# A change to a kernel

A Trainium2 kernel in raw Bass. Each change is traced through the code before it is run; then its result is given, and at the end why.

## The inputs

The reference program's inputs, by name, type and shape:

~~~text
x: float32 [2, 256, 128]
ctx_1024: float32 [2, 512, 128]
mask_BxSxS2_bk1: bool [2, 256, 512]
L0_attn_ln1_g: float32 [128]
L0_attn_ln1_b: float32 [128]
L0_attn_ln_g: float32 [128]
L0_attn_ln_b: float32 [128]
L0_attn_w1_w: float32 [128, 128]
L0_attn_w1_b: float32 [128]
L0_attn_v1_w: float32 [128, 128]
L0_attn_v1_b: float32 [128]
L0_attn_w2_w: float32 [128, 128]
L0_attn_w2_b: float32 [128]
L0_attn_conv_w: float32 [128, 1, 3]
L0_attn_dt_w: float32 [128, 128]
L0_attn_dt_b: float32 [128]
L0_attn_Bp_w: float32 [128, 16]
L0_attn_Bp_b: float32 [16]
L0_attn_Cp_w: float32 [128, 16]
L0_attn_Cp_b: float32 [16]
L0_attn_A_log: float32 [128, 16]
L0_attn_D_p: float32 [128]
L0_attn_ln2_g: float32 [128]
L0_attn_ln2_b: float32 [128]
L0_attn_ff1_w: float32 [128, 384]
L0_attn_ff1_b: float32 [384]
L0_attn_ff2_w: float32 [384, 128]
L0_attn_ff2_b: float32 [128]
L0_xattn_cos: float32 [512, 32]
L0_xattn_sin: float32 [512, 32]
L0_xattn_ln_lat_g: float32 [128]
L0_xattn_ln_lat_b: float32 [128]
L0_xattn_ln_ctx_g: float32 [128]
L0_xattn_ln_ctx_b: float32 [128]
L0_xattn_Wq: float32 [128, 1024]
L0_xattn_Wkv: float32 [128, 2048]
L0_xattn_Wo: float32 [1024, 128]
L0_xattn_bo: float32 [128]
L0_ffn_router_w: float32 [8, 128]
L0_ffn_expert_w1: float32 [8, 512, 128]
L0_ffn_expert_w2: float32 [8, 128, 512]
L1_attn_Wd_q_w: float32 [128, 64]
L1_attn_Wd_q_b: float32 [64]
L1_attn_Wu_q_w: float32 [64, 128]
L1_attn_Wu_q_b: float32 [128]
L1_attn_Wq_r_w: float32 [64, 128]
L1_attn_Wq_r_b: float32 [128]
L1_attn_Wk_r_w: float32 [128, 128]
L1_attn_Wk_r_b: float32 [128]
L1_attn_Wd_kv_w: float32 [128, 64]
L1_attn_Wd_kv_b: float32 [64]
L1_attn_Wu_k_w: float32 [64, 128]
L1_attn_Wu_k_b: float32 [128]
L1_attn_Wu_v_w: float32 [64, 128]
L1_attn_Wu_v_b: float32 [128]
L1_attn_Wo_w: float32 [128, 128]
L1_attn_Wo_b: float32 [128]
L1_xattn_Wq: float32 [128, 16, 8]
L1_xattn_bq: float32 [16, 8]
L1_xattn_Wk: float32 [128, 16, 8]
L1_xattn_bk: float32 [16, 8]
L1_xattn_Wv: float32 [128, 16, 8]
L1_xattn_bv: float32 [16, 8]
L1_xattn_Wo: float32 [16, 8, 128]
L1_xattn_bo: float32 [128]
L1_ffn_gate_w: float32 [32, 128]
L1_ffn_e_bias: float32 [32]
L1_ffn_up_w: float32 [32, 64, 128]
L1_ffn_down_w: float32 [32, 128, 64]
L1_ffn_shared_up_w: float32 [256, 128]
L1_ffn_shared_down_w: float32 [128, 256]
~~~

## The kernel

This version passes the check below. Parts that the changes do not touch are left out, as marked.

~~~python
from contextlib import ExitStack
import numpy as np
from concourse import mybir
P = 128
D = 128
B, T = 2, 256
N = B * T
NJ = N // P
CS = 512
NC_TILES = B * CS // P
STATE = 16
GD = P // STATE
NG = D // GD
H = 16
# ... lines 15 to 44 left out
def program(nc, a, out):
# ... lines 46 to 48 left out
    with ctx:
# ... lines 50 to 116 left out
        xT = sb("xT", [P, N])
# ... lines 118 to 215 left out
        S = {k: sem(k) for k in (
# ... lines 217 to 219 left out
            "spread_d", "spread_x", "dA_done", "dBx_done", "scan_done", "hC_done", "y_ps",
# ... lines 221 to 225 left out
            "dn0_acc", "stored",
            "cdown_ps", "cdown_done", "qk_ps", "qk_done", "va_ps", "va_done",
            "kx_ps", "kx_done", "vx_ps", "vx_done", "mask_done",
            "g1_ps", "g1_exp", "cmb_done", "cmbT_ps", "cms_done", "up1_ps", "relu_done", "cb_ps",
            "h1_done", "sq_done", "y1_ps", "ones",
            "scratch", "x_stack", "x_zero0", "x_zero1", "fours_pool", "fours_dve", "fours_act", "nm_ps", "ones_col", "sel_k", "a_k_parts",
            "x_k_parts")}
        for L in "ax":
            for k in ("q_parts", "spread_ps", "spread", "smax_ps",
                      "redmax", "mT_ps", "nm_done", "nm_stack0", "nm_stack1", "s_ps", "e_exp",
                      "e_used", "o_sb",
                      "oT_ps", "o_norm", "aT_ps", "aT_done", "y_ps"):
                S[f"{L}_{k}"] = sem(f"{L}_{k}")
        def tiles_of(name):
            return NC_TILES if name == "ctx" else NJ // B if name in HALVES else NJ
        def normed_tiles(name, j=None):
            tiles = [tiles_of(n) for n in NORMS[:NORMS.index(name) + 1]]
            return sum(tiles) if j is None else sum(tiles[:-1]) + j + 1
        def own(eng, chain):
            count = [0]
            def link(ins, beside=None):
                count[0] += 1
                at = count[0]
                ins.then_inc(chain, 1)
                if beside:
                    beside()
                eng.wait_ge(chain, at)
            return link
        ORDER = ([(0, 0), (0, 1), (1, 0), (1, 1), (2, 0), (3, 0), (2, 1), (3, 1)]
                 + [(q, i) for i in (2, 3) for q in range(4)])
        QUADS = ([(0, 0, 1), (0, 0, 2), (0, 1, 1), (0, 1, 2), (1, 0, 1), (0, 2, 1), (1, 1, 1), (1, 2, 1)]
                 + [(0, 2, 2)] + [(1, i, 2) for i in range(PARTS)]
                 + [(kind, i, q) for q in (3, 0) for kind in range(2) for i in range(PARTS)])
        QUAD_SEMS = {1: ("second_quads", 1), 2: ("late_quads", 1), 3: ("second_quads", 2), 0: ("late_quads", 2)}
# ... lines 260 to 266 stand in the diff
        def heads_of(L, k):
            b, i = divmod(k, H // GROUP[L])
            return b, GROUP[L] * i
        def row_steps(L):
            return 2 * GROUP[L] * KEYS[L] // 512
        def row_of(L, m):
            k, i = divmod(m, row_steps(L))
            b, h = heads_of(L, k)
            return b, i % 2, h + i // 2 * (512 // KEYS[L])
        def first_slots(L):
            slots = []
            for m in range(AHEAD[L]):
# ... lines 279 to 285 stand in the diff
            slots, m, last = [], AHEAD[L], groups(L)
            k = sum(kind == "max" for kind, _ in first_slots(L))
            for n in range(B * (H // 4) * KEYS[L] // P):
                ready = k < last and (k + 1) * row_steps(L) <= m
                if L == "a" and ready:
                    slots.append((n, ("max", k)))
                rate = 3 if not ready and (L == "x" or n < 2) else 2
                for i in range(m, min(m + rate, last * row_steps(L))):
                    slots.append((n, ("row", i)))
# ... lines 295 to 300 stand in the diff
            first = first_slots(L)
            cycle = FIRST_BANKS[L]
            banks = [cycle[i % len(cycle)] for i in range(len(first))]
            if L == "x":
                banks[-2:] = [6, 7]
            return ([(None, s, bank) for s, bank in zip(first, banks)]
                    + [(n, s, 6 + i % 2) for i, (n, s) in enumerate(later_slots(L))])
        def first_banks(L):
            return [(s, bank) for n, s, bank in placed_slots(L) if n is None]
        def slots_beside(L, n):
            return [(s, bank) for at, s, bank in placed_slots(L) if at == n]
        def before_in_bank(L, slot):
            placed = placed_slots(L)
            at = [s for _, s, _ in placed].index(slot)
            same = [s for n, s, bank in placed[:at] if bank == placed[at][2]]
            return same[-1] if same else None
        UP1 = (2, 3, 0, 1)
        FF_BANKS = (0, 3, 5)
        K_FIRST = 9
        def key_banks(n):
            return ((6, 7), (6, 7), (4, 3), (1, 2), (6, 7), (4, 3), (6, 7), (5, 2))[n] if n < 8 else (7, 6)
        NU = (SH + C1) // 2
        def hidden(b, u):
            return hsh[:, b, :] if u == 0 else hh[:, b, u - 1, :]
        UNITS = [(x, None) for x in range(E0 // 2)] + [(x, b) for b in range(B) for x in range(E0 // 2, E0)]
        NU0, WHOLE = len(UNITS), E0 // 2
        def tiles0(k):
            b = UNITS[k][1]
            return range(NJ) if b is None else range(2 * b, 2 * b + 2)
        def cols0(k):
            b = UNITS[k][1]
            return slice(0, N) if b is None else slice(b * T, (b + 1) * T)
        def ups0(k):
            return F0 * k if k <= WHOLE else F0 * WHOLE + F0 // 2 * (k - WHOLE)
        def up_bank0(k, c):
            return (F0 * k + c) % 3 if k < WHOLE else (1, 0)[c]
        def hidden0(k, c):
            return eh0[:, k % 2, c, :] if k < WHOLE else eh0_half[:, k % 2, c, :]
        def down_bank0(k):
            return 5 + k % 2 if k < WHOLE else (5, 2)[k % 2]
        def pair(bank, i):
            return ps[:, bank, i * T:(i + 1) * T]
        FRONT = ({"xT": pair(4, 0), "cdown": pair(4, 1), "kr": pair(6, 0), "ks": pair(6, 1),
                  "ku": pair(3, 0), "qr": pair(7, 0), "qs": pair(7, 1), "qu": pair(4, 0)},
                 {"xT": pair(5, 0), "cdown": pair(5, 1), "kr": pair(0, 0), "ks": pair(0, 1),
                  "ku": pair(7, 0), "qr": pair(6, 0), "qs": pair(6, 1), "qu": pair(5, 0)})
        def spread_bank(n):
            return (6, 3)[n % 2] if n < H // 2 else (3, 6)[n % 2]
        NM0 = {"a": 0, "x": groups("a")}
        def half(t, b):
            return t[:, b * NJ // B:(b + 1) * NJ // B, :].rearrange("p j d -> p (j d)")
# ... lines 352 to 359 stand in the diff
            at = k * T if CHAIN_BANKS[L][b] == (7, 7) else 0
            return ps[:, CHAIN_BANKS[L][b][k], at:at + T]
# ... lines 362 to 370 stand in the diff
            sp.wait_ge(S[f"x_zero{half}"], 2 - half)
            for c in range(PARTS * PARTS):
                sp.dma_start(ks["x"][DH * c:DH * c + DH, heads, :],
                             scr_kx[P // 2 * half:P // 2 * half + P // 2, c // PARTS, :]
                             .rearrange("(h d) t -> d h t", d=DH)).then_inc(S["x_stack"], 16)
            sp.dma_start(ks["x"][STACK:ROWS, heads, :], ones_rows[:, heads, :]
                         ).then_inc(S["x_stack"], 16)
        @block.sync
        def _(sp):
            sp.dma_start(x[:], a["x"]).then_inc(ld["x"], 16)
            sp.dma_start(rowv[:], a["rowv"].partition_broadcast(P)).then_inc(ld["rowv"], 16)
            sp.dma_start(vec[:], a["vec"]).then_inc(ld["vec"], 16)
            sp.dma_start(ident[:], a["ident"]).then_inc(ld["ident"], 16)
            sp.dma_start(w_mix[:], a["w_mix"]).then_inc(ld["mix"], 16)
            sp.dma_start(sel_g[:], a["sel_g"]).then_inc(ld["sel"], 16)
            sp.dma_start(sel_y[:], a["sel_y"]).then_inc(ld["sel"], 16)
            sp.dma_start(cx[:], a["cx"]).then_inc(ld["cx"], 16)
            sp.dma_start(w_ff[:], a["w_ff"]).then_inc(ld["ff"], 16)
            sp.dma_start(w_x1[:], a["w_x1"]).then_inc(ld["x1"], 16)
            sp.dma_start(rope0[:], a["rope0"]).then_inc(ld["rope0"], 16)
            sp.dma_start(w_x0[:], a["w_x0"]).then_inc(ld["x0"], 16)
            sp.dma_start(neg_i[:], a["neg_i"]).then_inc(ld["mask"], 16)
            sp.dma_start(w_r0[:], a["w_r0"]).then_inc(ld["e0"], 16)
            sp.dma_start(w_a1[:], a["w_a1"]).then_inc(ld["a1"], 16)
            sp.dma_start(w_u1[:], a["w_u1"]).then_inc(ld["a1"], 16)
            sp.dma_start(rope1[:], a["rope1"]).then_inc(ld["a1"], 16)
            sp.dma_start(w_g1[:], a["w_g1"]).then_inc(ld["e1"], 16)
            sp.dma_start(w_sh[:], a["w_sh"]).then_inc(ld["e1"], 16)
            sp.dma_start(eb[:], a["eb"].partition_broadcast(P)).then_inc(ld["e1"], 16)
            for kind, i, q in QUADS:
                name, turn = QUAD_SEMS[q]
                if turn == 2:
                    sp.wait_ge(S[name], 16 * 2 * PARTS)
# ... lines 404 to 448 left out
        def _(pool):
# ... lines 450 to 557 left out
            def minus_parts(L, k):
                m, done = k % 2, S[f"{L}_nm_done"]
                src, parts = nm[0:GROUP[L], m, :], nmp[0:GROUP[L], m, :, :]
# ... lines 561 to 563 left out
                nc.gpsimd.tensor_copy(parts[:, 0, :], src).then_inc(done, 1)
                pool.wait_ge(done, PARTS * k + 1)
                link(nc.gpsimd.tensor_tensor(src, src, parts[:, 0, :], ALU.subtract))
                nc.gpsimd.tensor_copy(parts[:, 1, :], src).then_inc(done, 1)
                pool.wait_ge(done, PARTS * k + 2)
                nc.gpsimd.tensor_tensor(parts[:, 2, :], src, parts[:, 1, :], ALU.subtract
# ... lines 570 to 611 left out
        def _(act):
            link = own(act, act_own)
            def to_cols(dst, bank, ready, done, scale=None, bias=None, n=1):
                act.wait_ge(S[ready], n)
# ... lines 616 to 627 left out
            to_cols(xT[:], 0, "xT_ps", "xT_done", v("ln_g"), v("ln_b"), 1)
# ... lines 629 to 659 left out
            def evac0(c, kind):
# ... lines 661 to 666 left out
                elif kind in ("v0", "v1"):
# ... lines 668 to 684 left out
            to_cols(xT[:], 0, "xT_ps", "xT_done", v("ln2_g"), v("ln2_b"), 2)
# ... lines 686 to 690 left out
            to_cols(xT[:], 0, "xT_ps", "xT_done", v("lat_g"), v("lat_b"), 3)
# ... lines 692 to 709 left out
            to_cols(xT[:], 0, "xT_ps", "xT_done", n=4)
# ... lines 711 to 721 left out
            def front_cols(b):
                act.wait_ge(S["xT_ps"], 5 + b)
                nc.scalar.activation(xT[:, b * T:(b + 1) * T], FRONT[b]["xT"], ACT.Copy
# ... lines 725 to 748 left out
                nc.scalar.activation(ex1[:, n % 3, :].rearrange("p (r n) -> p r n", r=2),
                                     ps[:, 2 * (n % 2):2 * (n % 2) + 2, :], ACT.Exp, scale=scale
                                     ).then_inc(S[f"{L}_e_exp"], 1)
            def attend_a():
                def spread(n):
                    kind, b, f = SPREADS[n]
                    act.wait_ge(S["a_spread_ps"], n + 1)
                    bank = spread_bank(n)
                    four = ps[:, bank:bank + 2, :].rearrange("p a (h t) -> p (a h) t", h=2)
                    if kind == "q":
                        ins = nc.scalar.activation(qs[:, b, 4 * f:4 * f + 4, :], four, ACT.Copy)
                    else:
                        ins = nc.scalar.activation(ks["a"][:, 4 * f:4 * f + 4, b * T:(b + 1) * T], four,
                                                   ACT.Identity, bias=ones_col[:])
                    ins.then_inc(S["a_spread"], 1)
                act.wait_ge(S["ones_col"], 1)
                gather_four(0)
                for n in range(6):
                    spread(n)
                front_cols(1)
                spread(6)
                spread(7)
                front_latent(1)
                minus_max("a", 0, dict(first_banks("a"))["max", 0])
                set_table(ACT.Exp)
                gather_four(1)
                for n in range(8, 16):
                    spread(n)
                minus_max("a", 1, dict(first_banks("a"))["max", 1])
                for n in range(B * (H // 4) * KEYS["a"] // P):
                    exp_late("a", n)
                    for (kind, i), bank in slots_beside("a", n - 1) if n else ():
                        if kind == "max":
# ... lines 782 to 788 stand in the diff
                act.wait_ge(S["x_spread_ps"], n + 1)
                nc.scalar.activation(qs[:, b, h:h + 2, :],
                                     ps[:, bank, :].rearrange("p (h t) -> p h t", h=2), ACT.Copy
                                     ).then_inc(S["x_spread"], 1)
            def minus_max(L, k, bank):
                act.wait_ge(S[f"{L}_mT_ps"], k + 1)
                if k >= 2:
                    act.wait_ge(S[f"{L}_nm_done"], PARTS * (k - 1))
                nc.scalar.activation(nm[0:GROUP[L], k % 2, :], ps[0:GROUP[L], bank, 0:T], ACT.Copy,
                                     scale=-1.0).then_inc(S["nm_ps"], 1)
            def attend_x():
                for n in spreads_x(-1):
                    spread_x(n, 4 + n % 2)
                for (kind, i), bank in slots_beside("x", None):
                    if kind == "max":
                        minus_max("x", i, bank)
                        continue
                    for n in spreads_x(i):
                        spread_x(n, 4 + n % 2)
                    if i == SECOND["xT"]:
                        half_cols("a", 1)
                for n in range(B * (H // 4) * KEYS["x"] // P):
                    exp_late("x", n)
# ... lines 812 to 817 stand in the diff
                        half_cols("x", 0)
                    if n == BESIDE["x"]["router"] + 1:
                        gate_exp(0)
            def attended_cols(L, b):
                act.wait_ge(S[f"{L}_aT_ps"], b + 1)
                nc.scalar.activation(aoT1[:, b * T:(b + 1) * T], chain(L, b, 0), ACT.Copy
                                     ).then_inc(S[f"{L}_aT_done"], 1)
            def half_cols(L, b):
                act.wait_ge(S["xT_ps"], 7 + 2 * "ax".index(L) + b)
                nc.scalar.activation(xT[:, b * T:(b + 1) * T], chain(L, b, 0), ACT.Copy
                                     ).then_inc(S["xT_done"], 1)
            def gate_exp(b):
                act.wait_ge(S["g1_ps"], b + 1)
                nc.scalar.activation(lg1[:, 0, 2 * b:2 * b + 2],
                                     chain("x", b, 1)[:, 0:2 * E1].rearrange("p (j e) -> p j e", j=2),
                                     ACT.Exp, scale=-1.0).then_inc(S["g1_exp"], 1)
            def relu(b, u):
                i = NU * b + u
                act.wait_ge(S["up1_ps"], i + 1)
                nc.scalar.activation(rl[:, i % 4, :], ps[:, UP1[i % 4], :], ACT.Relu
                                     ).then_inc(S["relu_done"], 1)
            def square(b, u):
                i = NU * b + u
                act.wait_ge(S["relu_done"], i + 1)
                nc.scalar.activation(hidden(b, u), rl[:, i % 4, :], ACT.Square
                                     ).then_inc(S["sq_done"], 1)
            attend_a()
            attend_x()
            for u in range(NU):
                relu(0, u)
                if u == 0:
                    attended_cols("x", 1)
                if u == XT_AFTER:
                    half_cols("x", 1)
# ... lines 852 to 860 left out
        def _(dve):
# ... lines 862 to 886 left out
            def split(src, parts, rest, done, before=0, op=None, by=None):
                if op is None:
                    nc.vector.tensor_copy(parts[0], src).then_inc(done, 1)
                    dve.wait_ge(done, before + 1)
                    link(nc.vector.tensor_tensor(rest, src, parts[0], ALU.subtract))
                else:
                    nc.vector.tensor_scalar(parts[0], src, by, None, op).then_inc(done, 1)
                    dve.wait_ge(done, before + 1)
                    link(nc.vector.scalar_tensor_tensor(rest, src, by, parts[0], op, ALU.subtract))
                nc.vector.tensor_copy(parts[1], rest).then_inc(done, 1)
                dve.wait_ge(done, before + 2)
                nc.vector.tensor_tensor(parts[2], rest, parts[1], ALU.subtract).then_inc(done, 1)
# ... lines 899 to 960 left out
            for s in range(NG):
                dve.wait_ge(S["spread_x"], s + 1)
# ... lines 963 to 993 left out
            def add_and_norm(bank, ready, n, res, name, meanwhile=None):
                dve.wait_ge(S[ready], n)
# ... lines 996 to 1131 left out
            def row_max(L, m, bank):
                b, q, h = row_of(L, m)
                heads = 512 // KEYS[L]
# ... lines 1135 to 1157 left out
            def kept(L, n):
                nk = KEYS[L] // P
                if n % nk == nk - 1:
                    i = n // nk
                    b, g = divmod(i, H // 4)
                    dve.wait_ge(S[f"{L}_e_used"], n + 1)
                    nc.vector.tensor_copy(og[:, g, b * T:(b + 1) * T], ps[:, 4 + i % 2, 0:T]
                                          ).then_inc(S[f"{L}_o_sb"], 1)
            def a_summed(b):
                dve.wait_ge(S["a_y_ps"], b + 1)
                dve.wait_ge(S["res_ready"], 4)
                link(nc.vector.tensor_tensor(half(summed, b), chain("a", b, 1),
                                             half(resid, b), ALU.add))
                statistics(f"post3_{b}", summed[:, 2 * b:2 * b + 2, :])
            def a_scaled(b):
                scaled(f"post3_{b}", summed[:, 2 * b:2 * b + 2, :], x[:, 2 * b:2 * b + 2, :])
            def attend_a():
                for (kind, i), bank in slots_beside("a", None):
                    if kind != "row":
                        continue
                    row_max("a", i, bank)
                    if i == 1:
                        front_scaled(1)
                    if i == 7:
                        rotated(1, "k")
                        rotated(1, "q")
                        gather_four("qa", 1, 0)
                dve.wait_ge(S["va_ps"], 1)
                dve.wait_ge(S["ones"], 2)
                nc.vector.tensor_tensor(
                    values_of("a"), ps[:, 0, :].rearrange("p (j h d) -> p j h d", j=NJ, h=H),
                    rv4("Wu_v_b").rearrange("p j (h d) -> p j h d", h=H), ALU.add
                ).then_inc(S["va_done"], 1)
                for n in range(B * (H // 4) * KEYS["a"] // P):
                    for (kind, i), bank in slots_beside("a", n):
                        if kind == "row":
# ... lines 1194 to 1204 stand in the diff
                dve.wait_ge(S["qk_ps"], 13 + b)
                split(chain("a", b, 1), [parts1["qx"][:, i, cols] for i in range(3)],
                      cv[:, 0, cols], S["x_q_parts"], PARTS * b, ALU.add, v("bq"))
                gather_four("qx", b, 0)
            def attend_x(factor):
                for (kind, i), bank in slots_beside("x", None):
                    if kind == "row":
                        row_max("x", i, bank)
                        if i == SECOND["xT"]:
                            a_scaled(1)
                        if i == SECOND["parts"]:
                            query_parts(1)
                for n in range(B * (H // 4) * KEYS["x"] // P):
                    for (kind, i), bank in slots_beside("x", n):
                        if kind == "row":
                            row_max("x", i, bank)
                    kept("x", n)
                    if n == TURNED["x"]:
                        normed_rows("x", 0, factor)
                    if n == BESIDE["x"]["y"]:
                        x_summed(0)
                        x_scaled(0)
                    router = n - BESIDE["x"]["router"] - 2
                    if router == 0:
                        scored(0)
                    if router == 1:
                        grouped(0)
                    if router == 2:
                        picked(0)
                    if router == 3:
                        weighed(0)
                normed_rows("x", 1, factor)
            def x_summed(b):
# ... lines 1238 to 1292 left out
            def weighed(b):
                J = slice(2 * b, 2 * b + 2)
                link(nc.vector.scalar_tensor_tensor(lg1[:, 0, J], sel1[:, 1, J, 0:E1], 0.5 * FAR,
                                                    lg1[:, 2, J], ALU.is_ge, ALU.mult))
                link(nc.vector.tensor_reduce(den0[:, 0, J], lg1[:, 0, J], AX.X, ALU.add))
                link(nc.vector.tensor_scalar(den0[:, 0, J], den0[:, 0, J], 1e-20, None, ALU.add))
                link(nc.vector.reciprocal(den0[:, 1, J], den0[:, 0, J]))
                nc.vector.scalar_tensor_tensor(
                    cmb[:, J], lg1[:, 0, J], 2.5,
                    den0[:, 1, J].rearrange("p (j o) -> p j o", o=1).broadcast_to([P, 2, E1]),
                    ALU.mult, ALU.mult).then_inc(S["cmb_done"], 1)
            def spread_weights(b):
                cols, bank = slice(b * T, (b + 1) * T), (5, 7)[b]
                dve.wait_ge(S["cmbT_ps"], b + 1)
                got = ps[0:E1, bank, 0:T]
                link(nc.vector.tensor_copy(cmp_[:, 0, cols], got))
                link(nc.vector.tensor_tensor(cmf[:, 1, cols], got, cmp_[:, 0, cols], ALU.subtract))
                link(nc.vector.tensor_copy(cmp_[:, 1, cols], cmf[:, 1, cols]))
                link(nc.vector.tensor_tensor(cmp_[:, 2, cols], cmf[:, 1, cols], cmp_[:, 1, cols],
                                             ALU.subtract))
                for i in range(PARTS):
                    ins = nc.vector.tensor_copy(cms[E1 * i:E1 * (i + 1), cols], cmp_[:, i, cols])
                ins.then_inc(S["cms_done"], 1)
            def gated(b, u):
                i, k = NU * b + u, (NU - 1) * b + u - 1
                dve.wait_ge(S["cb_ps"], k + 1)
                dve.wait_ge(S["sq_done"], i + 1)
                nc.vector.tensor_tensor(hidden(b, u), ps[:, 6 - k % 2, :], hidden(b, u), ALU.mult
                                        ).then_inc(S["h1_done"], 1)
            def y_summed(b):
                dve.wait_ge(S["y1_ps"], b + 1)
                link(nc.vector.tensor_tensor(half(summed, b), ps[:, ACC[b], 0:T], half(x, b), ALU.add))
                statistics(f"post5_{b}", summed[:, 2 * b:2 * b + 2, :])
# ... lines 1326 to 1332 stand in the diff
            x_summed(1)
            gated(0, 1)
            x_scaled(1)
            for u in (2, 3):
                gated(0, u)
            scored(1)
            grouped(1, (4, 5, 6))
            picked(1, (7, 8))
            weighed(1)
            spread_weights(1)
            for u in (1, 2):
                gated(1, u)
            y_summed(0)
            for u in (3, 4):
                gated(1, u)
            y_scaled(0)
            for u in range(5, NU):
                gated(1, u)
            y_summed(1)
            y_scaled(1)
        @block.tensor
        def _(pe):
            def mm(o, lhsT, rhs, start=True, stop=True, shared=False):
                return nc.tensor.matmul(o, lhsT, rhs, start=start, stop=stop, skip_group_check=shared)
            def idle_work(bank, n):
                for _ in range(n):
                    mm(ps[:, bank, 0:P], ident[:], ident[:])
            def to_cols(bank, src, done, norm=None):
                for j in range(NJ):
                    if norm:
                        pe.wait_ge(norm_out, normed_tiles(norm, j))
                    ins = nc.tensor.transpose(ps[:, bank, j * P:(j + 1) * P], src[:, j, :], ident[:])
                ins.then_inc(S[done], 1)
# ... lines 1366 to 1376 left out
            mm(ps[:, 1, :], w_mix[:, 0, :], xT[:]).then_inc(S["w1_ps"], 1)
            mm(ps[:, 2, :], w_mix[:, 1, :], xT[:]).then_inc(S["v1_ps"], 1)
# ... lines 1379 to 1411 left out
            def first_spread(kind, s):
# ... lines 1413 to 1416 left out
                ins.then_inc(S[("spread_d", "spread_x")[kind]], 1)
# ... lines 1418 to 1425 left out
            for s, (q, i) in enumerate(ORDER):
# ... lines 1427 to 1434 left out
                mm(ps[:, 2 + s % 2, :], sel_g[:, i, :], quads[:, 1, q, :]
                   ).then_inc(S["spread_x"], 1)
# ... lines 1437 to 1453 left out
            for c in range(FF):
                if c == 1:
                    pe.wait_ge(S["k0_mul"], 6)
                mm(ps[:, FF_BANKS[c], :], w_ff[:, c, :], xT[:]).then_inc(S["ff_ps"], 1)
# ... lines 1458 to 1505 left out
            mm(ps[:, 3, :], w_x0[:, 0, 3, :], xT[:]).then_inc(S["q0_ps"], 1)
# ... lines 1507 to 1513 left out
            for n in range(4 * NPAIR):
                c, u = divmod(n, 4)
                later = K_FIRST + c
                if c + 1 < NPAIR and u == 0:
                    pe.wait_ge(S["k0_mul"], 2 * later)
                    mm(ps[:, 6, :], w_x0[:, c + 1, 3, :], xT[:]).then_inc(S["q0_ps"], 1)
                elif c + 1 < NPAIR and u == 1:
                    keys0(later, (0,))
                elif c + 1 < NPAIR and u == 2:
                    pe.wait_ge(S["q0_done"], c + 2)
                    keys0(later, (1,))
                elif c + 1 == NPAIR:
# ... lines 1526 to 1557 left out
            for j in range(NJ):
                ins = mm(ps[:, 4, j * E0:(j + 1) * E0], xT[:, j * P:(j + 1) * P], w_r0[:])
            ins.then_inc(S["r0_ps"], 1)
            def up0(k, cs=()):
                expert = UNITS[k][0]
                for c in cs if cs else range(F0 if k < WHOLE else F0 // 2):
# ... lines 1564 to 1567 left out
                    if k < WHOLE:
                        ins = mm(ps[:, bank, :], w_up0[:, expert, c * P:(c + 1) * P], xT[:])
                    else:
                        for i in range(2):
                            ins = mm(pair(bank, i), w_up0[:, expert, (2 * c + i) * P:(2 * c + i + 1) * P],
                                     xT[:, cols0(k)])
# ... lines 1574 to 1587 left out
            def front_cols(b):
                for q in range(2):
                    pe.wait_ge(norm_out, normed_tiles(f"post2_{b}", q))
                    ins = nc.tensor.transpose(FRONT[b]["xT"][:, q * P:(q + 1) * P],
                                              x[:, 2 * b + q, :], ident[:])
                ins.then_inc(S["xT_ps"], 1)
            def front_products(b):
                pe.wait_ge(ld["a1"], 48)
                pe.wait_ge(S["xT_done"], 5 + b)
                rhs = xT[:, b * T:(b + 1) * T]
# ... lines 1598 to 1615 left out
            def spread_a(n):
# ... lines 1617 to 1620 left out
                        pe.wait_ge(S[f"fours_{who}"], PARTS * at if who == "pool" else at)
                if n == 0:
                    pe.wait_ge(S["sel_k"], PARTS)
                    pe.wait_ge(S["qk_done"], 2)
                if n == H // 2:
                    pe.wait_ge(S["a_spread"], n)
                elif n >= 2:
                    pe.wait_ge(S["a_spread"], n - 1)
                if n == H // 2 + 1:
                    pe.wait_ge(S["qk_done"], 4)
                for r in range(4):
                    dst = pair(spread_bank(n) + r // 2, r % 2)
                    if kind == "q":
                        ins = mm(dst, sel_s[:, r, :], fours[:, f, b * T:(b + 1) * T])
                    else:
                        ins = mm(dst, sel_k[:, r, :], fours_k[:, f, b * T:(b + 1) * T])
                ins.then_inc(S["a_spread_ps"], 1)
            up0(0)
            for k in range(NU0 - 3):
                up0(k + 1)
                down0(k)
            front_cols(0)
            up0(NU0 - 2, (0,))
            front_products(0)
            up0(NU0 - 2, (1,))
            latent_products(0)
            down0(NU0 - 3)
            up0(NU0 - 1)
            down0(NU0 - 2)
            pe.wait_ge(ld["sel_s"], 32)
            spread_a(0)
            down0(NU0 - 1)
            def used(L, slot):
# ... lines 1654 to 1659 stand in the diff
                b, q, h0 = row_of(L, m)
                j = 2 * b + q
                if L == "a":
                    pe.wait_ge(S["a_spread"], max(SPREADS.index((kind, b, h0 // 4)) for kind in "kq") + 1)
                else:
                    pe.wait_ge(S["x_spread"], H // 2 * b + h0 // 2 + 1)
                for h in range(512 // KEYS[L]):
                    ins = mm(ps[:, bank, h * KEYS[L]:(h + 1) * KEYS[L]],
                             qs[:, b, h0 + h, q * P:(q + 1) * P],
                             ks[L][:, h0 + h, b * KEYS[L]:(b + 1) * KEYS[L]])
                ins.then_inc(S[f"{L}_smax_ps"], 1)
            def max_cols(L, k, bank):
                b, h0 = heads_of(L, k)
                pe.wait_ge(S[f"{L}_redmax"], (k + 1) * row_steps(L))
                for q in range(2):
                    ins = nc.tensor.transpose(ps[0:GROUP[L], bank, q * P:(q + 1) * P],
                                              mx[L][:, 2 * b + q, h0:h0 + GROUP[L]], ident[:])
                ins.then_inc(S[f"{L}_mT_ps"], 1)
            def spread_x(n, bank):
                b, u = divmod(n, H // 2)
                f, i = divmod(u, 2)
                if f:
                    pe.wait_ge(S["fours_pool"], PARTS * (GATHERED["pool"].index(("qx", b, f)) + 1))
                else:
                    pe.wait_ge(S["fours_dve"], GATHERED["dve"].index(("qx", b, 0)) + 1)
                for r in range(2):
                    ins = mm(ps[:, bank, r * T:(r + 1) * T], sel_s[:, 2 * i + r, :],
                             fours[:, f, b * T:(b + 1) * T])
                ins.then_inc(S["x_spread_ps"], 1)
            def fill_slot(L, slot, bank, idle=0):
                kind, i = slot
                before = before_in_bank(L, slot)
                if before:
                    used(L, before)
# ... lines 1694 to 1699 stand in the diff
                nk = KEYS[L] // P
                b, g, k = n // (4 * nk), n // nk % 4, n % nk
                if n >= 2:
                    pe.wait_ge(S[f"{L}_e_exp"], n - 1)
                group = (16 * b + 4 * g) // GROUP[L]
                if k == 0 and 4 * g % GROUP[L] == 0:
                    pe.wait_ge(S[f"{L}_nm_stack{group % 2}"], 16 * PARTS * (group // 2 + 1))
                for r in halves:
                    bank = 2 * (n % 2) + r
                    for i in range(2):
                        h = 4 * g + 2 * r + i
                        ins = mm(ps[:, bank, i * T:(i + 1) * T],
                                 ks[L][:, h, b * KEYS[L] + k * P:b * KEYS[L] + (k + 1) * P],
                                 qs[:, b, h, :], L == "a" or i == 0, L == "a", L == "x")
                    if L == "x":
                        for i in range(2):
                            ins = mm(ps[:, bank, i * T:(i + 1) * T], neg_i[:], mk[:, b, k, :],
                                     False, i == 1, True)
                if 1 in halves:
                    ins.then_inc(S[f"{L}_s_ps"], 1)
            def values(L, n):
                nk = KEYS[L] // P
                b, g, k = n // (4 * nk), n // nk % 4, n % nk
                i = n // nk
                pe.wait_ge(S[f"{L}_e_exp"], n + 1)
                if k == 0 and i >= 2:
                    pe.wait_ge(S[f"{L}_o_sb"], i - 1)
                for r in range(4):
                    ins = mm(ps[32 * r:32 * r + 32, 4 + i % 2, 0:T],
                             v1[L][:, b * nk + k, 2 * DH * (4 * g + r):2 * DH * (4 * g + r) + 32],
                             ex1[:, n % 3, r * T:(r + 1) * T],
                             k == 0, k == nk - 1)
                ins.then_inc(S[f"{L}_e_used"], 1)
            def out_rows(L, b, gs):
                if b == 0:
                    used(L, ("max", groups(L) - 1))
                elif L == "x":
# ... lines 1737 to 1759 left out
            def half_cols(L, b):
                name = f"post{3 + 'ax'.index(L)}_{b}"
                for q in range(2):
                    pe.wait_ge(norm_out, normed_tiles(name, q))
                    ins = nc.tensor.transpose(chain(L, b, 0)[:, q * P:(q + 1) * P],
                                              x[:, 2 * b + q, :], ident[:])
                ins.then_inc(S["xT_ps"], 1)
            def queries(b):
                pe.wait_ge(S["xT_done"], 7 + b)
                mm(chain("a", b, 1), w_x1[:, 0, :], xT[:, b * T:(b + 1) * T]
                   ).then_inc(S["qk_ps"], 1)
            def attend_a():
                total = B * (H // 4) * KEYS["a"] // P
# ... lines 1773 to 1775 left out
                for slot, bank in slots_beside("a", None):
                    if slot == ("row", 8):
                        idle_work(2, 8)
                        for n in (8, 9, 10, 11):
                            spread_a(n)
                    fill_slot("a", slot, bank, 1 if slot in (("row", 0), ("row", 1), ("row", 8)) else 0)
                    if slot == ("row", 1):
                        spread_a(5)
                    if slot == ("row", 3):
                        front_cols(1)
                        spread_a(6)
                    if slot == ("row", 5):
                        spread_a(7)
                    if slot == ("row", 6):
                        front_products(1)
                    if slot == ("max", 0):
                        latent_products(1)
                    if slot in (("row", 9), ("row", 11), ("row", 13)):
                        spread_a(12 + (slot[1] - 9) // 2)
                spread_a(15)
                values_a()
                for slot, bank in slots_beside("a", None)[-2:]:
                    used("a", slot)
                pe.wait_ge(S["va_done"], 1)
                pe.wait_ge(S["a_spread"], len(SPREADS))
                logits("a", 0)
                for n in range(total):
                    if n + 1 < total:
                        logits("a", n + 1)
                    for slot, bank in slots_beside("a", n):
                        fill_slot("a", slot, bank)
                    if n == TURNED["a"]:
                        out_rows("a", 0, range(H // 4))
                    if n == BESIDE["a"]["aT"]:
# ... lines 1810 to 1823 stand in the diff
                pe.wait_ge(S["a_o_sb"], 2 * (H // 4))
                for n in spreads_x(-1):
                    spread_x(n, 4 + n % 2)
                pe.wait_ge(S["mask_done"], 2)
                pe.wait_ge(S["vx_done"], 2)
                pe.wait_ge(S["x_stack"], 2 * 16 * (PARTS * PARTS + 1))
                for slot, bank in slots_beside("x", None):
                    fill_slot("x", slot, bank, 1)
                    if slot[0] == "row":
                        for n in spreads_x(slot[1]):
                            pe.wait_ge(S["x_spread"], n - 1)
                            spread_x(n, 4 + n % 2)
                        if slot[1] == SECOND["xT"]:
                            half_cols("a", 1)
# ... lines 1838 to 1844 stand in the diff
                    for slot, bank in beside[:1]:
                        fill_slot("x", slot, bank)
                    if n + 1 < total:
                        logits("x", n + 1, (0,))
                    for slot, bank in beside[1:2]:
                        fill_slot("x", slot, bank)
                    if n + 1 < total:
                        logits("x", n + 1, (1,))
                    for slot, bank in beside[2:]:
                        fill_slot("x", slot, bank)
                    if n == TURNED["x"]:
                        out_rows("x", 0, range(H // 4))
                    if n == total - 2:
                        pe.wait_ge(S["xT_done"], 9)
                        pe.wait_ge(S["g1_exp"], 1)
                        out_rows("x", 1, range(H // 4 - 1))
                    if n == BESIDE["x"]["aT"]:
                        attended_cols("x", 0)
                    if n == BESIDE["x"]["y"]:
                        attended_rows("x", 0)
                    if n == BESIDE["x"]["xT"]:
                        half_cols("x", 0)
                    if n == BESIDE["x"]["router"]:
                        router(0)
                    values("x", n)
                out_rows("x", 1, (H // 4 - 1,))
                up1(0, 0)
                up1(0, 1)
                weights_cols(0)
                attended_cols("x", 1)
                up1(0, 2)
                attended_rows("x", 1)
            def router(b):
                pe.wait_ge(ld["e1"], 80)
                pe.wait_ge(S["xT_done"], 9 + b)
                for q in range(2):
                    j = 2 * b + q
                    ins = mm(chain("x", b, 1)[:, q * E1:(q + 1) * E1], xT[:, j * P:(j + 1) * P], w_g1[:])
                ins.then_inc(S["g1_ps"], 1)
            def up1(b, u):
# ... lines 1885 to 1887 left out
                for k in range(2):
                    m = 2 * u + k
                    w = w_sh[:, m, :] if m < SH else w_up1[:, m - SH, :]
                    ins = mm(ps[:, UP1[i % 4], k * T:(k + 1) * T], w, xT[:, b * T:(b + 1) * T])
# ... lines 1892 to 1932 left out
            half_cols("x", 1)
# ... lines 1934 to 1936 left out
            router(1)
# ... lines 1938 to 2055 left out
~~~

## The check

Each version is built for the chip and then run in the instruction-level simulator with its race detector on. The run must end, and the outputs must be finite and agree with the reference within bounds. A version can fail by a data race, a semaphore race, a deadlock, NaN or inf, wrong values, a read of memory that it has not written, or a refusal by the build. The simulator fills memory that was never written with NaN and refuses most reads of bytes that still belong to an earlier tile.

## Change 1, to the kernel above

~~~diff
--- before.py
+++ after.py
@@ -260,7 +260,7 @@
         SUMMED = ((0, 2, 4, 5), (1, 3, 6, 7), (8, 9, 10, 11), (12, 13, 14, 15))
         KEYS = {"a": T, "x": CS}
         GROUP = {"a": 8, "x": 4}
-        AHEAD = {"a": 16, "x": 18}
+        AHEAD = {"a": 16, "x": 14}
         FIRST_BANKS = {"a": (1, 2), "x": (6, 7, 2, 3)}
         def groups(L):
             return B * H // GROUP[L]
@@ -279,7 +279,7 @@
                 slots.append(("row", m))
                 if L == "a" and (m + 1) % row_steps(L) == 0:
                     slots.append(("max", m // row_steps(L)))
-                if L == "x" and m % row_steps(L) == 1 and m > 1:
+                if L == "x" and m % row_steps(L) == 0 and m:
                     slots.append(("max", m // row_steps(L) - 1))
             return slots
         def later_slots(L):
@@ -295,6 +295,8 @@
                 m += rate
                 if L == "x" and ready:
                     slots.append((n, ("max", k)))
+                if L == "x" and n < H // 2:
+                    slots.append((n, ("spread", H // 2 + n)))
                 k += ready
             return slots
         def placed_slots(L):
@@ -352,8 +354,8 @@
         ACC = (4, 3)
         def first_in(L, banks):
             return [s for n, s, bank in placed_slots(L) if n is None and bank in banks][-1]
-        TURNED = {"a": 9, "x": 19}
-        BESIDE = {"a": {"aT": 11, "y": 12}, "x": {"aT": 20, "y": 21, "xT": 24, "router": 25}}
+        TURNED = {"a": 8, "x": 21}
+        BESIDE = {"a": {"aT": 10, "y": 11, "xT": 14}, "x": {"aT": 22, "y": 23, "xT": 25, "router": 26}}
         TURNED_BANKS = {"a": ((6, 7), (0, 1)), "x": ((6, 7), (6, 7))}
         CHAIN_BANKS = {"a": ((6, 7), (0, 1)), "x": ((6, 7), (7, 7))}
         def chain(L, b, k):
@@ -362,9 +364,9 @@
         def spreads_x(m):
             if m < 0:
                 return [0, 1]
-            return [m - 2] if 8 <= m < AHEAD["x"] else [2 + m // 2] if m % 2 else []
+            return [2 + m // 2] if m % 2 and m < H - 4 else []
         XT_AFTER, ROUTER_AFTER = 6, 7
-        SECOND = {"xT": 1, "q": 3, "parts": 5}
+        SECOND = {"xT": 1, "q": 4, "parts": 8}
         block = ctx.enter_context(nc.Block())
         def stack_x(sp, half):
             heads = slice(HB * half, HB * half + HB)
@@ -782,7 +784,8 @@
                             minus_max("a", i, bank)
                     if n == BESIDE["a"]["aT"] + 1:
                         attended_cols("a", 0)
-                half_cols("a", 0)
+                    if n == BESIDE["a"]["xT"]:
+                        half_cols("a", 0)
                 attended_cols("a", 1)
             def spread_x(n, bank):
                 b, h = divmod(2 * n, H)
@@ -812,6 +815,9 @@
                     for (kind, i), bank in slots_beside("x", n - 1) if n else ():
                         if kind == "max":
                             minus_max("x", i, bank)
+                    for (kind, i), bank in slots_beside("x", n):
+                        if kind == "spread":
+                            spread_x(i, bank)
                     if n == BESIDE["x"]["aT"] + 1:
                         attended_cols("x", 0)
                     if n == BESIDE["x"]["xT"] + 1:
@@ -1194,11 +1200,12 @@
                             row_max("a", i, bank)
                     if n == BESIDE["a"]["y"] + 1:
                         a_summed(0)
-                    if n == B * (H // 4) * KEYS["a"] // P - 1:
+                    if n == BESIDE["a"]["y"] + 2:
                         a_scaled(0)
                     kept("a", n)
                     if n == TURNED["a"]:
                         normed_rows("a", 0, 1.0)
+                query_parts(0)
                 normed_rows("a", 1, 1.0)
             def query_parts(b):
                 cols = slice(b * T, (b + 1) * T)
@@ -1326,7 +1333,6 @@
             def y_scaled(b):
                 scaled(f"post5_{b}", summed[:, 2 * b:2 * b + 2, :], normed[:, 2 * b:2 * b + 2, :])
             attend_a()
-            query_parts(0)
             a_summed(1)
             attend_x(1.0 / float(np.sqrt(np.float32(DH))))
             spread_weights(0)
@@ -1654,6 +1660,8 @@
                 kind, i = slot
                 if kind == "row":
                     pe.wait_ge(S[f"{L}_redmax"], i + 1)
+                elif kind == "spread":
+                    pe.wait_ge(S["x_spread"], i + 1)
                 else:
                     pe.wait_ge(S["nm_ps"], NM0[L] + i + 1)
             def rows(L, m, bank):
@@ -1694,6 +1702,8 @@
                 if kind == "row":
                     idle_work(bank, idle)
                     rows(L, i, bank)
+                elif kind == "spread":
+                    spread_x(i, bank)
                 else:
                     max_cols(L, i, bank)
             def logits(L, n, halves=(0, 1)):
@@ -1810,14 +1820,16 @@
                         attended_cols("a", 0)
                     if n == total - 1:
                         out_rows("a", 1, range(H // 4 - 1))
+                    if n == BESIDE["a"]["xT"]:
+                        half_cols("a", 0)
+                    if n == BESIDE["a"]["xT"] + 1:
+                        queries(0)
                     values("a", n)
                     if n == BESIDE["a"]["y"]:
                         attended_rows("a", 0)
             def attend_x():
                 total = B * (H // 4) * KEYS["x"] // P
-                half_cols("a", 0)
                 out_rows("a", 1, (H // 4 - 1,))
-                queries(0)
                 attended_cols("a", 1)
                 attended_rows("a", 1)
                 idle_work(2, 8)
@@ -1838,7 +1850,7 @@
                         if slot[1] == SECOND["q"]:
                             queries(1)
                 logits("x", 0)
-                pe.wait_ge(S["x_spread"], H)
+                pe.wait_ge(S["x_spread"], H // 2)
                 used("x", first_in("x", (2, 3)))
                 for n in range(total):
                     beside = slots_beside("x", n)
~~~

### Trace

1. Hunks in order.
- `AHEAD["x"]` 18→14: fewer x rows before the loop.
- x `first_slots`: the max slot follows a row with `m % 8 == 0`.
- `later_slots`: adds ("spread", 8+n) for n<8, in banks 6/7.
- `TURNED`/`BESIDE`: new trip numbers, and an "xT" entry for "a".
- `spreads_x`: early spreads only. `SECOND`: q=4, parts=8.
- ACT: `half_cols("a", 0)` moves into the loop; `attend_x` gains later spreads.
- DVE: `a_scaled(0)` comes earlier; `query_parts(0)` precedes `normed_rows("a", 1, 1.0)`.
- PE: `used` and `fill_slot` handle spreads; `half_cols("a", 0)` and `queries(0)` move into `attend_a`; the `x_spread` wait becomes H//2.

2. First x slots. `row_steps("x")` is 8 and there are 8 groups, so 64 rows. The list is row0..row8, max0, row9..row13, 15 slots. The cycle gives rows 0..7 banks 6,7,2,3,6,7,2,3; row8 6, max0 7, row9 2, row10 3, row11 6; the override gives row12 6 and row13 7. `max_cols` for max0 waits redmax 8, which DVE gives from rows 0..7, all issued before it. Consecutive use of bank 6 by row11 and row12 is closed by `used("x", before)`: redmax 12.

3. Early spreads. `spreads_x(-1)` gives 0,1; odd m=1,3,5,7,9,11 give 2..7. That is eight, matching `pe.wait_ge(S["x_spread"], H // 2)`, which frees banks 4/5 for `values`. Row m needs x_spread m//4+1: row13 needs 4, and spread 3 comes after row3. ACT walks the same list, with max0 between row8 and row9, as PE does.

4. Later slots by hand (m=14, k=1).
- n=0: rows 14,15,16, spread8.
- n=1: rows 17,18, max1, spread9.
- n=2: 19,20,21, spread10. n=3: 22,23,24, spread11.
- n=4: 25,26, max2, spread12.
- n=7: 33,34, max3, spread15.
- max4 at n=10, max5 at 13, max6 at 16; n=18: rows 62,63; n=19: max7 alone.

Rows reach 63 and eight maxima are placed. The first eight trips have four slots each, so every spread takes bank 7.

5. Do producer and reader agree on the bank of a spread? PE passes `bank` from `slots_beside`, and ACT's `spread_x(i, bank)` uses the same list. Reuse: row18 in bank 7 at n=1 follows spread8, so `elif kind == "spread"` waits x_spread 9. ACT gives that at its trip 0, after `exp_late("x", 0)`, whose logits are already issued. At n=2, row19 waits for max1's nm_ps; ACT's trip 2 needs only logits 2, issued at PE trip 1, before its minus_max. No cycle. DVE filters `kind == "row"`.

6. Do rows and logits of b=1 find `qs` written? Row 32 at n=6 waits x_spread 9; spread8 was at n=0. Row 63 waits 8+7+1=16. `logits("x", 16)` runs at PE trip 15; by then bank 7's next slot after spread15 (in trip 8) has waited x_spread 16. The old users of `qs[:, 1]` are the "a" matmuls, earlier on PE than the spread matmul ACT waits for. Matmuls complete in program order, as the Trainium skill's TensorE page states.

7. A removed ordering: the early list used to hold b=1 spreads, and those waited for the gather after `query_parts(1)`. `queries(1)` writes bank 1, and `logits("x", 0)` overwrites banks 0/1. Can logits overtake the DVE read? Its nm_stack0 wait comes from max0, hence redmax 8, while `query_parts(1)` now runs after row 8. Redmax 8 alone does not cover it. However, row12 on PE waits redmax 12, and DVE reaches row_max 9..11 only after `split` has waited on its own increments (`dve.wait_ge(done, before + 1)`, then `link`) following each read of bank 1. PE passes row12 before `logits("x", 0)`, so the read has ended. For bank 0, `queries(1)` waits xT_done 8. Both banks are ordered.

8. Does the moved `queries(1)` stall? PE `half_cols("a", 1)` follows row1 and DVE `a_scaled(1)` follows row_max 1; ACT half_cols follows its spread 2; PE `queries(1)` follows row4; DVE takes qk_ps 14 after row 8. All forward. Spread8 waits `fours_dve`, filled after row 8 on DVE. Spread10 waits for Pool's gather; Pool's order is left out, but this gather still needs only `x_q_parts`, and on PE it still stands after max0 and, at n=2, after max1. Formerly it preceded max1. If Pool gathers before minus 1, max1's nm waits only for that gather, which DVE has fed already. If after, PE's row19 needs only ACT's nm_ps, not Pool. Either way no cycle appears.

9. Stack deadlines and semaphores. Group g is needed by `logits(4g)` at PE trip 4g-1: max1 n=1 against 3, max2 4 against 7, max3 7 against 11, max4 10 against 15, max7 19 against 27. At n=19 max7 is `beside[:1]`, so it is issued before the group 5 wait on nm_stack1. Could group 7's DMA help meet that 144? Both parities reuse `nmp[..., m, ...]`, and the lines guarding that reuse are left out; the former placement had max7 at n=17, already ahead of the same wait, so the relation is not new.

10. Attention "a". Later slots: rows 16..18, 19..21, 22–23, max2+24–25, …, 30–31 at n=6, max3 at n=7. `out_rows("a", 0)` at n=8 needs nm_ps of max3: ACT trip 8 does it after `exp_late("a", 8)`, whose logits were issued at PE trip 7. The fourth o_sb comes from kept(7), after values 7. Then aT at PE 10, ACT copy at 11, y at PE 11 after values 11, `a_summed(0)` at DVE 12, `a_scaled(0)` at 13, PE `half_cols` at 14, ACT 14, PE `queries(0)` at 15. ACT's trip 14 needs logits 14, from PE trip 13.

11. Numbering and banks. xT_ps: fronts 5,6, then "a" half 0 gives 7; `queries(0)` waits xT_done 7. Half 0 writes bank 6, last read by ACT's `attended_cols` (aT_done waited before y). `queries(0)` writes bank 7, read by `a_summed(0)` before norm_out. No slot uses 6/7 after n=7. `query_parts(0)` takes qk_ps 13 before `normed_rows("a", 1)`; PE issued that product before values 15, which kept(15) awaits. Row0/row1 of x reuse 6/7 without a `before`; `spread_x(0)` first waits `fours_dve`, placed after the split, so bank 7 is free.

12. End of x. `out_rows("x", 0)` at 21 waits max7, evacuated at ACT 20; redmax 64 is implied. aT 22, ACT 23, y 23 before values 23; DVE `x_summed` follows kept(23) and is fed. xT 25, ACT 26; router 26, gate_exp 27; scored 28, grouped 29, picked 30, weighed 31, the last trip. PE trip 30 waits g1_exp 1, already possible.

13. Weighing. Every traced chain runs forward, and each new bank reuse has a wait. The riskiest access is `logits("x", 0)` over bank 1 after the late `query_parts(1)`; row12's `pe.wait_ge(S[f"{L}_redmax"], i + 1)` through `used` closes it. Unseen Pool and `out_rows` lines leave some doubt. A pass is forecast.

Verdict before the run: it passes the check (chance of passing: 86 in 100).

### Result

The version passed the check. It also gave the right result on a Trainium2 chip.

## Why change 1 passed

A near version deadlocked:

~~~text
DeadlockException: Deadlock detected!
simulate(): machine quiescent with 14 timeline(s) still parked — deadlock:
  Core 0: ACT waits for PE, PE waits for ACT.
  Core 0: ACT is stuck at I-1408 (EventSemaphore, just before kernel.py:751): x_s_ps (Sem246) is 21 and must be >= 22. PE I-4972 (Matmult, kernel.py:1362) would add 1, but comes 24 instructions after I-4940, where PE is stuck; 10 more instructions would add to it.
  Core 0: PE is stuck at I-4940 (EventSemaphore, just before kernel.py:1752): nm_ps (Sem214) is 11 and must be >= 12. ACT I-1417 (Activation, kernel.py:800) would add
~~~

From that version to this one:

~~~diff
--- before.py
+++ after.py
@@ -290,5 +290,5 @@
                 if L == "a" and ready:
                     slots.append((n, ("max", k)))
-                rate = 3 if not ready and (n >= H // 2 if L == "x" else n < 2) else 2
+                rate = 3 if not ready and (L == "x" or n < 2) else 2
                 for i in range(m, min(m + rate, last * row_steps(L))):
                     slots.append((n, ("row", i)))
@@ -355,6 +355,6 @@
         def first_in(L, banks):
             return [s for n, s, bank in placed_slots(L) if n is None and bank in banks][-1]
-        TURNED = {"a": 8, "x": 19}
-        BESIDE = {"a": {"aT": 10, "y": 11, "xT": 14}, "x": {"aT": 20, "y": 21, "xT": 24, "router": 25}}
+        TURNED = {"a": 8, "x": 21}
+        BESIDE = {"a": {"aT": 10, "y": 11, "xT": 14}, "x": {"aT": 22, "y": 23, "xT": 25, "router": 26}}
         TURNED_BANKS = {"a": ((6, 7), (0, 1)), "x": ((6, 7), (6, 7))}
         CHAIN_BANKS = {"a": ((6, 7), (0, 1)), "x": ((6, 7), (7, 7))}
~~~

PE itself feeds the wait that is easiest to break. `out_rows` for b=0 calls `used(L, ("max", groups(L) - 1))`, so x waits for max7, which is `nm_ps` 4+7+1 = 12. PE must therefore issue max7's transpose ahead of that call, so no later than trip `TURNED["x"]`, whose slots and logits come before `out_rows`, and ACT must be able to reach its `minus_max`.

In this version `rate = 3 if not ready and (L == "x" or n < 2) else 2` puts max7 at n=19. ACT evacuates it in trip 20, after `exp_late("x", 20)`, whose logits PE issues in trip 19. `TURNED["x"]` is 21, so the twelfth increment is already reachable.

The near version used rate 2 for n<8. Its later slots then run: max1 at 1, max2 at 5, max3 at 9, max4 at 12, max5 at 15, max6 at 18, max7 at 21. Yet `TURNED["x"]` was 19. PE stopped there with `nm_ps` 11 of 12, max7 still ahead in its own stream. By then PE had issued logits 0 to 20, so ACT had `x_s_ps` 21 and waited for 22. Both counts match the message.

The deciding rule comes from the code: a wait must not stand ahead, on the same queue, of the instruction that leads to its increment. Either hunk alone was not run.

The trace in hindsight. The forecast was right. Step 12 decided it: "out_rows("x", 0) at 21 waits max7, evacuated at ACT 20", resting on step 4's "n=19: max7 alone"; both recount correctly. Step 13 instead names `logits("x", 0)` over bank 1 as riskiest; step 7 does close that access. 

At least three places rest on left-out lines. Step 8 argues over both orders of Pool's gather without seeing its waits, step 9 leaves the guards of `nmp` reuse unseen and leans on max7's former trip 17 instead, and step 11 assumes an `aT_done` wait before y. The simulator result settles the doubt over Pool's gather for this schedule, and the correct chip result agrees.

To carry over. When a change moves slots between trips of a software-pipelined loop, recompute the trip in which the last slot is issued and check that no earlier trip on the same queue waits for its result.
